# A change to a kernel

A Trainium2 kernel in raw Bass. Each change is traced through the code before it is run; then its result is given, and at the end why.

## The inputs

From the reference program:

~~~python
kernel_name = 'mk_vit_tower_postln_d1_tok_img1024_r4_6b3ebd'
~~~

The reference program's inputs, by name, type and shape:

~~~text
x: float32 [16, 3, 96, 96]
L0_tok_W_lin: float32 [256, 768]
L0_tok_b_lin: float32 [256]
L0_tok_class_token: float32 [1, 1, 256]
L0_tok_position_embeddings: float32 [1, 37, 256]
L0_attn_Wq: float32 [256, 1024]
L0_attn_Wk: float32 [256, 1024]
L0_attn_Wv: float32 [256, 512]
L0_attn_Wa: float32 [256, 8]
L0_attn_Wb: float32 [256, 8]
L0_attn_Wg: float32 [256, 512]
L0_attn_Wo: float32 [512, 256]
L0_attn_A_log: float32 [8]
L0_attn_dt_bias: float32 [8]
L0_attn_conv_q: float32 [1024, 4]
L0_attn_conv_k: float32 [1024, 4]
L0_attn_conv_v: float32 [512, 4]
L0_attn_o_norm_w: float32 [64]
L0_ffn_weight_q: int8 [256, 256]
L0_ffn_weight_scale: float32 [256]
L0_ffn_bias: float32 [256]
~~~

## The kernel

This version passes the check below. Parts that the changes do not touch are left out, as marked.

~~~python
from contextlib import ExitStack
import numpy as np
import concourse.bass as bass
from concourse import mybir
F32 = mybir.dt.float32
BF16 = mybir.dt.bfloat16
I8 = mybir.dt.int8
I32 = mybir.dt.int32
ALU = mybir.AluOpType
ACT = mybir.ActivationFunctionType
AX = mybir.AxisListType
P = 128
NSEQ, T, TP = 16, 37, 40
NT = NSEQ * TP
SPT = 3
TT = SPT * TP
NTILE = -(-NSEQ // SPT)
NTP = NTILE * TT
D = 256
DC = D // P
NF = 6
NPATCH = T - 1
H, KD, VD = 8, 128, 64
NPAIR = H // 2
KS = 4
BL = 10
NB = TP // BL
HSEQ = NSEQ // 2
HTOK = HSEQ * T
HALF = SPT * TT
EPS_NORM2 = 1e-12
EPS_RMS = 1e-5
EPS_LN = 1e-5
EPS_Q = 1e-6
MAGIC = 12582912.0
NR = (BL - 1) * (BL - 1)
TRI = 2 * BL
C_ID = 0
C_IDB = C_ID + P
C_ME = C_IDB + NT
C_MD = C_ME + NT
C_BO = C_MD + NT
C_LOC = C_BO + TT
C_TI = C_LOC + BL
C_END = C_TI + 2 * NTILE * BL
PART = 32
KPART = 2 * PART + H
def tiles_of(half):
    return [(n, min(TT, NT - n * TT), (n - half * SPT) * TT) for n in range(half * SPT, (half + 1) * SPT)]
ZEROED = 1 + 2 * 5 + 2 + 4 + 4
def first(pair):
    return isinstance(pair, int) and pair == 0
def rows_of(n):
    return min(TT, NT - n * TT)
def vit_layer(nc, xT, wlin, wq, wk, wv, wg, wab, wo, pos, vecs, taps, adt, onw, consts, sels, wffn, fvec, out):
    with ExitStack() as ctx:
        def sb(name, shape, dt=F32):
            return ctx.enter_context(nc.sbuf_tensor(name, shape, dt))
        def bank(name, dt=F32):
            return ctx.enter_context(nc.psum_tensor(name, [P, 2048 // mybir.dt.size(dt)], dt))
        def sem(name):
            return ctx.enter_context(nc.semaphore(name))
# ... lines 63 to 75 left out
        wo_sb = sb("wo_sb", [P, NPAIR, D])
        wf8 = sb("wf8", [P, DC * D // 4], I32)
        wf = sb("wf", [P, DC, D], BF16)
        fv_sb = sb("fv_sb", [TT, 2, D])
        idb16 = sb("idb16", [P, P], BF16)
        hT = sb("hT", [P, DC, NTP])
# ... lines 82 to 95 left out
        XPW = KS - 1 + NT
# ... lines 97 to 109 left out
        mhalf_c = sb("mhalf_c", [TT, 2 * NTILE])
# ... lines 111 to 114 left out
        EM = [EMs[:, h, :, :] for h in range(2)]
# ... lines 116 to 124 left out
        ZP = [ZPs[:, h, :, :, :] for h in range(2)]
        R = sb("R", [TT, NTILE, 2, VD])
# ... lines 127 to 133 left out
        OT = sb("OT", [P, NPAIR * NT])
# ... lines 135 to 139 left out
        h1, h1b = [tiles_in(x_sb[:, :, :].rearrange("p f n -> p (f n)"), j) for j in range(2)]
        hr = tiles_in(wlin_sb[:, :, :].rearrange("p f n -> p (f n)"))
        x2 = tiles_in(EMs[:, :, :, :].rearrange("p h m t -> p (h m t)"))
        res = sb("res", [TT, NTILE, D])
        f2 = tiles_in(ZPs[:, :, :, :, :].rearrange("p h n m t -> p (h n m t)"))
        st1 = sb("st1", [TT, NTILE, 6])
        mv1 = sb("mv1", [TT, NTILE, 2])
        rs1 = sb("rs1", [TT, NTILE])
        amax = sb("amax", [TT, NTILE])
        qs = sb("qs", [TT, NTILE])
        rqs = sb("rqs", [TT, NTILE])
        hq = sb("hq", [TT, NTILE, D], BF16)
        hqT = sb("hqT", [P, NTILE, DC, TT], BF16)
        st2 = sb("st2", [TT, NTILE, 6])
        mv2 = sb("mv2", [TT, NTILE, 2])
        ve = sb("ve", [TT, 2, NTILE])
        rs2 = sb("rs2", [TT, NTILE])
        nm1 = sb("nm1", [TT, NTILE])
        nmr = sb("nmr", [TT, NTILE])
        hello = sb("hello", [P, 1])
        ident = cst[:, C_ID:C_ID + P]
# ... lines 161 to 167 left out
        PA = [bank("PA0"), bank("PA1")]
        PS = [bank("PS0"), bank("PS1")]
        PR = ctx.enter_context(nc.psum_tensor("PR", [P, 2, 512], F32))
        PRF = PR[:, :, :].rearrange("p b n -> p (b n)")
        PQ = NTILE * NR
        PYV = ctx.enter_context(nc.psum_tensor("PYV", [P, 2, 512], F32))
        PY = [PYV[:, 0, :], PYV[:, 1, :]]
        PX = [PA[0], PA[1], PS[0], PS[1]]
        PSB = [PR[:, n, :].bitcast(BF16) for n in range(2)]
# ... lines 177 to 184 left out
        zeroed = sem("zeroed")
# ... lines 186 to 218 left out
        zp_copied = sem("zp_copied")
# ... lines 220 to 222 left out
        gate_silu = sem("gate_silu")
        osq_done = sem("osq_done")
        o_step = sem("o_step")
        og_made = sem("og_made")
# ... lines 227 to 229 left out
        ot_copied = sem("ot_copied")
        wo_ready = sem("wo_ready")
        ln1_step = sem("ln1_step")
        h1_made = sem("h1_made")
        q_step = sem("q_step")
        hr_made = sem("hr_made")
        hqT_made = sem("hqT_made")
        ffn_step = sem("ffn_step")
        ln2_step = sem("ln2_step")
        rs1_made = sem("rs1_made")
        h1b_made = sem("h1b_made")
        rs2_made = sem("rs2_made")
        nmr_made = sem("nmr_made")
        nm1_made = sem("nm1_made")
        hq_made = sem("hq_made")
        res_made = sem("res_made")
        x1_done = sem("x1_done")
        qT_done = sem("qT_done")
        ffn_done = sem("ffn_done")
        stored = sem("stored")
# ... lines 250 to 252 left out
        def _(sp):
            for j in range(NF):
                sp.dma_start(x_sb[:, j, :], xT[j]).then_inc(patch_loaded[j], 16)
                sp.dma_start(wlin_sb[:, j, :], wlin[j]).then_inc(patch_loaded[j], 16)
            sp.dma_start(cst[:, :], consts).then_inc(cst_loaded, 16)
            sp.dma_start(wg_sb[:, :], wg).then_inc(wg_loaded, 16)
            with sp.Fori(1, NPAIR) as q:
                sp.wait_ge(proj_done, q * 10 - 10 + 4)
                sp.dma_start(wk_sb[:, :, :], wk[bass.ds(q, 1)].rearrange("a p c n -> (a p) c n")).then_inc(wk_loaded, 16)
                sp.wait_ge(proj_done, q * 10 - 10 + 8)
                sp.dma_start(wq_sb[:, :, :], wq[bass.ds(q, 1)].rearrange("a p c n -> (a p) c n")).then_inc(wq_loaded, 16)
                sp.wait_ge(proj_done, q * 10)
                sp.dma_start(wv_sb[:, :, :], wv[bass.ds(q, 1)].rearrange("a p c n -> (a p) c n")).then_inc(wv_loaded, 16)
            for n in range(NTILE):
                r = rows_of(n)
                sp.wait_ge(res_made, n + 1)
                sp.dma_start(out[n * TT:n * TT + r, :], res[0:r, n, :]).then_inc(stored, 16)
            sp.wait_ge(stored, 16 * NTILE)
        @block.gpsimd
        def _(gp):
            gp.memset(hT[:, :, :], 0.0).then_inc(zeroed, 1)
            for c in range(5):
                gp.memset(xp[c][:, :], 0.0).then_inc(zeroed, 1)
                gp.memset(kqv[c][:, NT:], 0.0).then_inc(zeroed, 1)
            for h in range(2):
                gp.memset(qsq[h][:, NT:], 0.0).then_inc(zeroed, 1)
            for h in range(2):
                gp.memset(Xd[h][:, NT:], 0.0).then_inc(zeroed, 1)
                gp.memset(EM[h][:, :, NT:], 0.0).then_inc(zeroed, 1)
            gp.memset(half_c[:, :], 0.5).then_inc(zeroed, 1)
            gp.memset(mhalf_c[:, :], -0.5).then_inc(zeroed, 1)
            gp.memset(ones[:, :], 1.0).then_inc(zeroed, 1)
            gp.memset(parts[:, :], 0.0).then_inc(zeroed, 1)
            gp.wait_ge(cst_loaded, 16)
            gp.wait_ge(zeroed, ZEROED)
            def off_diagonal(h, v):
                gp.wait_ge(scores_read, v * 8 + 2 * h + 2)
                gp.tensor_tensor(EM[h][:, 0, 0:NT], Xf[h][:, :], mask_e, ALU.mult).then_inc(et_made, 1)
            def k_norm(v):
                gp.wait_ge(blk_step, v * 6 + 3)
                gp.tensor_tensor(kn[:, :], n2[:, :], half_c[:, :], ALU.pow).then_inc(kn_made, 1)
            def o_scale(h, u):
                gp.wait_ge(o_step, u * 4 + 2 * h + 2)
                gp.tensor_tensor(onrm[h][:, :], omean[h][:, :], mhalf_c[:, 0:NTILE], ALU.pow).then_inc(onrm_made, 1)
                gp.wait_ge(onrm_made, u * 2 + h + 1)
                gp.wait_ge(og_made, u * 2 + h + 1)
                gp.tensor_tensor(ogn[:, :, h, :], og[h][:, :, :],
                                 onrm[h][:, :].unsqueeze(2).broadcast_to([TT, NTILE, VD]),
                                 ALU.mult).then_inc(ogn_made, 1)
            def body(u, v):
                if v is not None:
                    off_diagonal(0, v)
                    off_diagonal(1, v)
                    k_norm(v)
                if u is not None:
                    o_scale(0, u)
                    o_scale(1, u)
            body(None, 0)
            with gp.Fori(0, NPAIR - 1) as p:
                body(p, p + 1)
            body(NPAIR - 1, None)
            gp.wait_ge(tail_loaded, 16 * 4)
            for n in range(NTILE + 2):
                if n < NTILE:
                    r = rows_of(n)
                    gp.wait_ge(ln1_step, 3 * n + 3)
                    gp.tensor_tensor(rs1[0:r, n:n + 1], ve[0:r, 0, n:n + 1], mhalf_c[0:r, 0:1], ALU.pow).then_inc(rs1_made, 1)
                if 1 <= n <= NTILE:
                    m = n - 1
                    r = rows_of(m)
                    gp.wait_ge(h1_made, m + 1)
                    gp.tensor_tensor(h1b[0:r, m, :], h1[0:r, m, :], fv_sb[0:r, 1, :], ALU.add).then_inc(h1b_made, 1)
                if n >= 2:
                    m = n - 2
                    r = rows_of(m)
                    gp.wait_ge(ln2_step, 3 * m + 3)
                    gp.tensor_tensor(rs2[0:r, m:m + 1], ve[0:r, 1, m:m + 1], mhalf_c[0:r, 0:1], ALU.pow).then_inc(rs2_made, 1)
        @block.scalar
        def _(act):
# ... lines 332 to 344 left out
            def copy_xp(c, half, w):
                act.wait_ge(proj_done, w * 10 + 2 * c + half + 1)
                if not first(w):
                    act.wait_ge(conv_tap[c], w * 3)
                dst = xp[c][:, KS - 1:XPW].rearrange("p (n t) -> p n t", t=TP)
                act.activation(dst[:, half * HSEQ:(half + 1) * HSEQ, 0:T],
                               PA[half][:, 0:HTOK].rearrange("p (n t) -> p n t", t=T),
                               ACT.Copy).then_inc(xp_copied, 1)
            def tap0(c, w):
                act.wait_ge(xp_copied, w * 10 + 2 * c + 2)
                if not first(w):
                    act.wait_ge(silu_done[c], w)
                act.activation(conv[c][:, 0:NT], xp[c][:, 0:NT], ACT.Copy,
                               scale=tap_sb[:, bass.ds(w * (5 * KS) + c * KS, 1)]).then_inc(conv0_made[c], 1)
            def silu(c, w):
                act.wait_ge(conv_tap[c], w * 3 + 3)
                if not first(w):
                    if c < 4:
                        act.wait_ge(scores_done, w * 8 - 2 + 2 * (c % 2))
                    else:
                        act.wait_ge(vtrans_done, w * 2)
                act.activation(kqv[c][:, 0:NT], conv[c][:, 0:NT], ACT.Silu).then_inc(silu_done[c], 1)
# ... lines 367 to 371 left out
            def gate_half(half, u):
                act.wait_ge(gate_done, u * 2 + half + 1)
                act.activation(gate[:, half * SPT:(half + 1) * SPT, :],
                               PA[half][0:TT, 0:SPT * 2 * VD].rearrange("p (n v) -> p n v", v=2 * VD),
                               ACT.Silu).then_inc(gate_silu, 1)
            def copy_zp(h, j, u):
                act.wait_ge(zp_done, u * 6 + 3 * h + j + 1)
                act.activation(ZP[h][:, 2 * j:2 * j + 2, :, :].rearrange("p n m t -> p (n m t)"),
                               PS[(3 * h + j) % 2][0:TT, 0:4 * TT], ACT.Copy).then_inc(zp_copied, 1)
            def square_o(h, u):
                act.wait_ge(solve_done, u * 8 + 6 + h + 1)
                act.activation(osq[h][:, :, :].rearrange("p n v -> p (n v)"), PY[h][0:TT, 0:NTILE * VD],
                               ACT.Square).then_inc(osq_done, 1)
            def copy_ot(half, u):
                act.wait_ge(otrans_done, u * 2 + half + 1)
                n = HALF if half == 0 else NT - HALF
                act.activation(OT[:, bass.ds(u * NT + half * HALF, n)], PA[half][:, 0:n],
                               ACT.Copy).then_inc(ot_copied, 1)
            act.wait_ge(small_loaded, 16 * 5)
            act.activation(expA[:, :], adt_sb[:, 0:1], ACT.Exp).then_inc(alpha_act, 1)
            act.wait_ge(zeroed, ZEROED)
            copy_xp(0, 0, 0)
            copy_xp(0, 1, 0)
# ... lines 395 to 421 left out
            def body(u, v, w):
                U, V, W = u is not None, v is not None, w is not None
                if W: copy_xp(0, 0, w)
                if U: copy_zp(0, 0, u)
                if U: copy_zp(0, 1, u)
                if W: copy_xp(0, 1, w)
                if U: copy_zp(0, 2, u)
                if U: copy_zp(1, 0, u)
                if V: silu(2, v)
                if U: copy_zp(1, 1, u)
                if U: copy_zp(1, 2, u)
                if V: square_q(0, v)
                if W: tap0(0, w)
                if V: silu(3, v)
                if W: copy_xp(1, 0, w)
                if V: square_q(1, v)
                if W: copy_xp(1, 1, w)
                if V: silu(4, v)
                if W: tap0(1, w)
                if W: copy_xp(2, 0, w)
                if W: copy_xp(2, 1, w)
                if W: tap0(2, w)
                if U: square_o(0, u)
                if U: square_o(1, u)
                if U: gate_half(0, u)
                if U: gate_half(1, u)
                if W: silu(0, w)
                if W: copy_xp(3, 0, w)
                if W: copy_xp(3, 1, w)
                if W: tap0(3, w)
                if W: silu(1, w)
                if W: copy_xp(4, 0, w)
                if W: copy_xp(4, 1, w)
                if U: copy_ot(0, u)
                if U: copy_ot(1, u)
                if W: tap0(4, w)
# ... lines 458 to 461 left out
            body(NPAIR - 1, None, None)
            for n in range(NTILE + 3):
                if n < NTILE:
                    r = rows_of(n)
                    act.wait_ge(ln1_step, 3 * n + 3)
                    act.wait_ge(nm1_made, n + 1)
                    act.activation(h1[0:r, n, :], PX[n % 4][0:r, 0:D], ACT.Identity, bias=nm1[0:r, n:n + 1],
                                   scale=rs1[0:r, n:n + 1]).then_inc(h1_made, 1)
                if 1 <= n <= NTILE:
                    m = n - 1
                    r = rows_of(m)
                    act.wait_ge(q_step, 3 * m + 3)
                    act.activation(hr[0:r, m, :], h1[0:r, m, :], ACT.Copy, bias=MAGIC, scale=rqs[0:r, m:m + 1]).then_inc(hr_made, 1)
                    act.wait_ge(hr_made, m + 1)
                    act.activation(hq[0:r, m, :], hr[0:r, m, :], ACT.Copy, bias=-MAGIC).then_inc(hq_made, 1)
                if n >= 3:
                    m = n - 3
                    r = rows_of(m)
                    act.wait_ge(nmr_made, m + 1)
                    act.activation(res[0:r, m, :], x2[0:r, m, :], ACT.Identity, bias=nmr[0:r, m:m + 1],
                                   scale=rs2[0:r, m:m + 1]).then_inc(res_made, 1)
        @block.vector
        def _(dve):
            dve.wait_ge(small_loaded, 16 * 5)
            for m in range(DC):
                dve.tensor_scalar(posb[:, m, :], pos_sb[:, m, 1:T], vec_sb[:, 0, m:m + 1], None, ALU.add).then_inc(h_step, 1)
            dve.tensor_tensor(clsp[:, :], vec_sb[:, 1, :], pos_sb[:, :, 0], ALU.add).then_inc(h_step, 1)
            dve.wait_ge(zeroed, ZEROED)
            dve.wait_ge(h_step, 3)
            hv = hT[:, :, 0:NT].rearrange("p c (n t) -> p c n t", t=TP)
# ... lines 492 to 634 left out
            def y_round(h, j, u):
                dve.wait_ge(solve_done, u * 8 + 2 * j + h + 1)
                dve.tensor_tensor(y[h][:, :, :], R[:, :, h, :],
                                  PY[h][0:TT, 0:NTILE * VD].rearrange("p (n v) -> p n v", v=VD),
                                  ALU.subtract).then_inc(y_made, 1)
            def o_gate(h, u):
                dve.wait_ge(osq_done, u * 2 + h + 1)
                dve.wait_ge(gate_silu, u * 2 + 2)
                dve.tensor_tensor(og[h][:, :, :], PY[h][0:TT, 0:NTILE * VD].rearrange("p (n v) -> p n v", v=VD),
                                  gate[:, :, h * VD:(h + 1) * VD], ALU.mult).then_inc(og_made, 1)
# ... lines 645 to 652 left out
            def body(u, v, w):
                U, V, W = u is not None, v is not None, w is not None
# ... lines 655 to 705 left out
            body(NPAIR - 2, NPAIR - 1, None)
            dve.wait_ge(tail_loaded, 16 * 4)
            dve.tensor_scalar(wo_sb[:, :, :], wo_sb[:, :, :], onw_sb[:, 0:1], None, ALU.mult).then_inc(wo_ready, 1)
            dve.tensor_copy(wf[:, :, :].rearrange("p c n -> p (c n)"), wf8[:, :].bitcast(I8)).then_inc(wo_ready, 1)
            dve.tensor_copy(idb16[:, :], ident).then_inc(wo_ready, 1)
            body(NPAIR - 1, None, None)
            def stats(n):
                r = rows_of(n)
                dve.wait_ge(x1_done, n + 1)
                dve.bn_stats(st1[0:r, n, :], PX[n % 4][0:r, 0:D]).then_inc(ln1_step, 1)
                dve.wait_ge(ln1_step, 3 * n + 1)
                dve.bn_aggr(mv1[0:r, n, :], st1[0:r, n, :]).then_inc(ln1_step, 1)
                dve.wait_ge(ln1_step, 3 * n + 2)
                dve.tensor_scalar(ve[0:r, 0, n:n + 1], mv1[0:r, n, 1:2], EPS_LN, None, ALU.add).then_inc(ln1_step, 1)
            def centre(n, mv, rs, nm, made, done):
                r = rows_of(n)
                dve.wait_ge(made, n + 1)
                dve.scalar_tensor_tensor(nm[0:r, n:n + 1], mv[0:r, n, 0:1], -1.0, rs[0:r, n:n + 1],
                                         ALU.mult, ALU.mult).then_inc(done, 1)
            def q_scale(n):
                r = rows_of(n)
                dve.wait_ge(h1_made, n + 1)
                dve.tensor_reduce(amax[0:r, n:n + 1], h1[0:r, n, :], AX.X, ALU.max, apply_absolute_value=True).then_inc(q_step, 1)
                dve.wait_ge(q_step, 3 * n + 1)
                dve.tensor_scalar(qs[0:r, n:n + 1], amax[0:r, n:n + 1], EPS_Q, 1.0 / 127.0, ALU.max, ALU.mult).then_inc(q_step, 1)
                dve.wait_ge(q_step, 3 * n + 2)
                dve.reciprocal(rqs[0:r, n:n + 1], qs[0:r, n:n + 1]).then_inc(q_step, 1)
            def clip(n):
                r = rows_of(n)
                dve.wait_ge(qT_done, n + 1)
                dve.tensor_scalar(hqT[:, n, :, 0:r], PSB[n % 2][:, 0:DC * TT].rearrange("p (c t) -> p c t", c=DC)[:, :, 0:r],
                                  -128.0, 127.0, ALU.max, ALU.min).then_inc(hqT_made, 1)
            def ln2(n):
                r = rows_of(n)
                dve.wait_ge(ffn_done, n + 1)
                dve.scalar_tensor_tensor(f2[0:r, n, :], PY[n % 2][0:r, 0:D], qs[0:r, n:n + 1], fv_sb[0:r, 0, :],
                                         ALU.mult, ALU.mult).then_inc(ffn_step, 1)
                dve.wait_ge(ffn_step, 2 * n + 1)
                dve.wait_ge(h1b_made, n + 1)
                dve.tensor_tensor(x2[0:r, n, :], f2[0:r, n, :], h1b[0:r, n, :], ALU.add).then_inc(ffn_step, 1)
                dve.wait_ge(ffn_step, 2 * n + 2)
                dve.bn_stats(st2[0:r, n, :], x2[0:r, n, :]).then_inc(ln2_step, 1)
                dve.wait_ge(ln2_step, 3 * n + 1)
                dve.bn_aggr(mv2[0:r, n, :], st2[0:r, n, :]).then_inc(ln2_step, 1)
                dve.wait_ge(ln2_step, 3 * n + 2)
                dve.tensor_scalar(ve[0:r, 1, n:n + 1], mv2[0:r, n, 1:2], EPS_LN, None, ALU.add).then_inc(ln2_step, 1)
            for n in range(NTILE + 4):
                if n < NTILE:
                    stats(n)
                if 1 <= n <= NTILE:
                    centre(n - 1, mv1, rs1, nm1, rs1_made, nm1_made)
                if 2 <= n <= NTILE + 1:
                    clip(n - 2)
                if 1 <= n <= NTILE:
                    q_scale(n - 1)
                if 2 <= n <= NTILE + 1:
                    ln2(n - 2)
                if 3 <= n <= NTILE + 2:
                    centre(n - 3, mv2, rs2, nmr, rs2_made, nmr_made)
        @block.tensor
        def _(pe):
            for j in range(NF):
                pe.wait_ge(patch_loaded[j], 32)
                for m in range(DC):
                    for half in range(2):
                        n = HSEQ * NPATCH
                        mm = pe.matmul((PA, PS)[m][half][:, 0:n], wlin_sb[:, j, m * P:(m + 1) * P],
                                       x_sb[:, j, half * n:(half + 1) * n], start=(j == 0), stop=(j == NF - 1))
            mm.then_inc(patch_done, 1)
            w_of = ((wk_sb, 0), (wk_sb, 1), (wq_sb, 0), (wq_sb, 1), (wv_sb, 0))
            landed = (wk_loaded, wk_loaded, wq_loaded, wq_loaded, wv_loaded)
            read = [None, None]
            def take(half, sem, value):
                if read[half] is not None:
                    pe.wait_ge(*read[half])
                read[half] = (sem, value)
            def project(c, half, w):
                if half == 0:
                    pe.wait_ge(landed[c], w * 16 + 16)
                wt, h = w_of[c]
                take(half, xp_copied, w * 10 + 2 * c + half + 1)
                for k in range(DC):
                    mm = pe.matmul(PA[half][:, 0:HTOK], wt[:, k, h * KD:(h + 1) * KD],
                                   hT[:, k, 0:NT].rearrange("p (n t) -> p n t", t=TP)[:, half * HSEQ:(half + 1) * HSEQ, 0:T],
                                   start=(k == 0), stop=(k == DC - 1))
                mm.then_inc(proj_done, 1)
            def gates(half, u):
                take(half, gate_silu, u * 2 + half + 1)
                for i, (n, _, _) in enumerate(tiles_of(half)):
                    for k in range(DC):
                        mm = pe.matmul(PA[half][0:TT, i * 2 * VD:(i + 1) * 2 * VD], hT[:, k, n * TT:(n + 1) * TT],
                                       wg_sb[:, bass.ds((u * DC + k) * (2 * VD), 2 * VD)], start=(k == 0), stop=(k == DC - 1))
                mm.then_inc(gate_done, 1)
# ... lines 799 to 842 left out
            def scores(k, v, u):
                q, h, half = k // 4, (k // 2) % 2, k % 2
                if k >= 2:
                    pe.wait_ge(scores_read, v * 8 + k - 1)
                elif u is not None:
                    pe.wait_ge(zp_copied, u * 6 + 5 + k)
                if half == 0:
                    pe.wait_ge(silu_done[2 * q + h], v + 1)
                    if q:
                        pe.wait_ge(silu_done[h], v + 1)
                for n, cols, off in tiles_of(half):
                    mm = pe.matmul(PS[k % 2][0:TT, off:off + cols], kT[h][:, n * TT:(n + 1) * TT],
                                   (kT, qT)[q][h][:, n * TT:n * TT + cols], start=True, stop=True)
                mm.then_inc(scores_done, 1)
# ... lines 857 to 861 left out
            def zp(h, j, u):
                i = 3 * h + j
                if j == 0:
                    pe.wait_ge(t0_made, u * 2 + h + 1)
                    pe.wait_ge(et_made, u * 2 + h + 1)
                if i < 2:
                    pe.wait_ge(scores_read, u * 8 + 8)
                else:
                    pe.wait_ge(zp_copied, u * 6 + i - 1)
                for n in (2 * j, 2 * j + 1):
                    mm = pe.matmul(PS[i % 2][0:TT, (n % 2) * 2 * TT:(n % 2 + 1) * 2 * TT], T0[h][:, n * TT:(n + 1) * TT],
                                   EM[h][:, :, n * TT:(n + 1) * TT], start=True, stop=True)
                mm.then_inc(zp_done, 1)
            def solve(h, j, u):
                if j == 0:
                    pe.wait_ge(zp_copied, u * 6 + 3 * h + 3)
                    pe.wait_ge(r_made, u * 4 + 4)
                else:
                    pe.wait_ge(y_made, u * 6 + 2 * (j - 1) + h + 1)
                for n in range(NTILE):
                    mm = pe.matmul(PY[h][0:TT, n * VD:(n + 1) * VD], ZP[h][:, n, 1 if j == NB - 1 else 0, :],
                                   y[h][:, n, :] if j else R[:, n, h, :], start=True, stop=True)
                mm.then_inc(solve_done, 1)
            def o_trans(half, u):
                pe.wait_ge(ogn_made, u * 2 + 2)
                take(half, ot_copied, u * 2 + half + 1)
                for n, cols, off in tiles_of(half):
                    mm = pe.transpose(PA[half][:, off:off + cols],
                                      ogn[0:cols, n, :, :].rearrange("p h v -> p (h v)"), cst[0:cols, C_ID:C_ID + cols])
                mm.then_inc(otrans_done, 1)
            def body(u, v, w):
                U, V, W = u is not None, v is not None, w is not None
                if V: spread_alpha(0, v)
                if W: project(0, 0, w)
                if U: zp(0, 0, u)
                if V: spread_alpha(1, v)
                if U: zp(0, 1, u)
                if W: project(0, 1, w)
                if U: zp(0, 2, u)
                if U: zp(1, 0, u)
                if U: solve(0, 0, u)
                if U: zp(1, 1, u)
                if U: zp(1, 2, u)
                if W: project(1, 0, w)
                if V: scores(0, v, u)
                if V: scores(1, v, u)
                if U: solve(1, 0, u)
                if V: scores(2, v, u)
                if U: solve(0, 1, u)
                if V: scores(3, v, u)
                if W: project(1, 1, w)
                if U: solve(1, 1, u)
                if V: scores(4, v, u)
                if V: scores(5, v, u)
                if W: project(2, 0, w)
                if U: solve(0, 2, u)
                if V: scores(6, v, u)
                if W: project(2, 1, w)
                if U: solve(1, 2, u)
                if V: q_norm(v)
                if V: scores(7, v, u)
                if V: v_trans(0, v)
                if V: v_trans(1, v)
                if U: solve(0, 3, u)
                if V: replicate(0, v)
                if V: replicate(1, v)
                if U: solve(1, 3, u)
                if U: gates(0, u)
                if U: gates(1, u)
                if W: project(3, 0, w)
                if W: project(3, 1, w)
                if W: project(4, 0, w)
                if W: project(4, 1, w)
                if U: o_trans(0, u)
                if U: o_trans(1, u)
# ... lines 937 to 942 left out
            body(NPAIR - 1, None, None)
            pe.wait_ge(wo_ready, 3)
            pe.wait_ge(ot_copied, 2 * NPAIR)
            def attn_out(n):
                r = rows_of(n)
                if n >= 4:
                    pe.wait_ge(h1_made, n - 3)
                for k in range(NPAIR):
                    pe.matmul(PX[n % 4][0:r, 0:D], OT[:, k * NT + n * TT:k * NT + n * TT + r], wo_sb[:, k, :],
                              start=(k == 0), stop=False)
                for c in range(DC):
                    mm = pe.matmul(PX[n % 4][0:r, c * P:(c + 1) * P], hT[:, c, n * TT:n * TT + r], ident,
                                   start=False, stop=(c == DC - 1))
                mm.then_inc(x1_done, 1)
            def q_trans(n):
                r = rows_of(n)
                pe.wait_ge(hq_made, n + 1)
                if n >= 2:
                    pe.wait_ge(hqT_made, n - 1)
                for c in range(DC):
                    mm = pe.transpose(PSB[n % 2][:, c * TT:c * TT + r], hq[0:r, n, c * P:(c + 1) * P], idb16[0:r, 0:r])
                mm.then_inc(qT_done, 1)
            def ffn(n):
                r = rows_of(n)
                pe.wait_ge(hqT_made, n + 1)
                if n >= 2:
                    pe.wait_ge(ffn_step, 2 * (n - 2) + 1)
                for c in range(DC):
                    mm = pe.matmul(PY[n % 2][0:r, 0:D], hqT[:, n, c, 0:r], wf[:, c, :], start=(c == 0), stop=(c == DC - 1))
                mm.then_inc(ffn_done, 1)
            for n in range(4):
                attn_out(n)
            for n in range(NTILE):
                q_trans(n)
                if n + 4 < NTILE:
                    attn_out(n + 4)
                ffn(n)
def constants():
# ... lines 981 to 985 left out
    c[0:TT, C_IDB:C_IDB + NT] = np.tile(np.eye(TT), (1, NTILE))[:, 0:NT]
    c[0:TT, C_ME:C_ME + NT] = np.tile(~own, (1, NTILE))[:, 0:NT]
    c[0:TT, C_MD:C_MD + NT] = np.tile(own, (1, NTILE))[:, 0:NT]
    c[0:TT, C_BO:C_BO + TT] = own
    c[0:TT, C_LOC:C_LOC + BL] = loc[:, None] == np.arange(BL)[None]
    c[0:TT, C_TI:C_TI + 2 * NTILE * BL] = np.tile(loc[:, None] == np.arange(BL)[None], (1, 2 * NTILE))
# ... lines 992 to 999 left out
def kernel(**inputs):
# ... lines 1001 to 1027 left out
    args = [nc.dram_tensor(k, v.shape, mybir.dt.from_np(v.dtype), kind="ExternalInput").ap() for k, v in arrays.items()]
    out = nc.dram_tensor("out_slots", (NT, D), F32, kind="ExternalOutput").ap()
# ... lines 1030 to 1033 left out
~~~

## The check

Each version is built for the chip and then run in the instruction-level simulator with its race detector on. The run must end, and the outputs must be finite and agree with the reference within bounds. A version can fail by a data race, a semaphore race, a deadlock, NaN or inf, wrong values, a read of memory that it has not written, or a refusal by the build. The simulator fills memory that was never written with NaN and refuses most reads of bytes that still belong to an earlier tile. The race detector takes semaphore waits and drains, with what follows from them, as order. Queue order serves between TensorE's matmuls and transposes, except in the row-tile case below; on another engine it does not order a compute instruction's write after an earlier compute instruction's read, whatever the distance. It also counts as data races, when nothing orders them, two engines on one PSUM bank and 32-partition quadrant, reads included; two matmuls from different row tiles of one tiling mode into one bank and quadrant; and two Pool instructions in which different Q7 cores both read or both write the same 16 partitions, the cores being counted from each operand's start partition. A wait on an engine's compute instruction covers its earlier compute instructions. Most reads of SBUF or PSUM bytes last written under another tensor's name are refused, padding included.

## Change 1, to the kernel above

~~~diff
--- before.py
+++ after.py
@@ -45,11 +45,15 @@
 C_END = C_TI + 2 * NTILE * BL
 PART = 32
 KPART = 2 * PART + H
+LN_STEPS = 2 * SPT + 1
+Q_STEPS = SPT + 2
 def tiles_of(half):
     return [(n, min(TT, NT - n * TT), (n - half * SPT) * TT) for n in range(half * SPT, (half + 1) * SPT)]
-ZEROED = 1 + 2 * 5 + 2 + 4 + 4
+ZEROED = 2 + 2 * 5 + 2 + 4 + 4
 def first(pair):
     return isinstance(pair, int) and pair == 0
+def last(pair):
+    return isinstance(pair, int) and pair == NPAIR - 1
 def rows_of(n):
     return min(TT, NT - n * TT)
 def vit_layer(nc, xT, wlin, wq, wk, wv, wg, wab, wo, pos, vecs, taps, adt, onw, consts, sels, wffn, fvec, out):
@@ -131,7 +135,7 @@
         onrm = [sb(f"onrm{h}", [TT, NTILE]) for h in range(2)]
         og = [sb(f"og{h}", [TT, NTILE, VD]) for h in range(2)]
         ogn = sb("ogn", [TT, NTILE, 2, VD])
-        OT = sb("OT", [P, NPAIR * NT])
+        OT = sb("OT", [P, NPAIR * NTP])
         zflat = ZPs[0:H, :, :, :, :].rearrange("p h n m t -> p (h n m t)")
         zabs, zexp, zln, zpos = [zflat[:, j * NT:(j + 1) * NT] for j in range(4)]
         zsp = Xf[0][0:H, :]
@@ -172,8 +176,13 @@
         PQ = NTILE * NR
         PYV = ctx.enter_context(nc.psum_tensor("PYV", [P, 2, 512], F32))
         PY = [PYV[:, 0, :], PYV[:, 1, :]]
-        PX = [PA[0], PA[1], PS[0], PS[1]]
-        PSB = [PR[:, n, :].bitcast(BF16) for n in range(2)]
+        def in_group(banks, n):
+            i = n % SPT
+            return banks[i // 2][0:TT, (i % 2) * D:(i % 2 + 1) * D]
+        PX = [in_group(PA, n) if n < SPT else in_group((PR[:, 0, :], PR[:, 1, :]), n) for n in range(NTILE)]
+        PF = [in_group(PY, n) for n in range(NTILE)]
+        PQT = [PS[n // SPT][:, :].bitcast(BF16)[:, (n % SPT) * DC * TT:(n % SPT + 1) * DC * TT]
+               .rearrange("p (c t) -> p c t", c=DC) for n in range(NTILE)]
         small_loaded = sem("small_loaded")
         cst_loaded = sem("cst_loaded")
         sel_loaded = sem("sel_loaded")
@@ -263,14 +272,18 @@
                 sp.dma_start(wq_sb[:, :, :], wq[bass.ds(q, 1)].rearrange("a p c n -> (a p) c n")).then_inc(wq_loaded, 16)
                 sp.wait_ge(proj_done, q * 10)
                 sp.dma_start(wv_sb[:, :, :], wv[bass.ds(q, 1)].rearrange("a p c n -> (a p) c n")).then_inc(wv_loaded, 16)
-            for n in range(NTILE):
-                r = rows_of(n)
-                sp.wait_ge(res_made, n + 1)
-                sp.dma_start(out[n * TT:n * TT + r, :], res[0:r, n, :]).then_inc(stored, 16)
-            sp.wait_ge(stored, 16 * NTILE)
+            tiled = out[0:NT // TT * TT, :].rearrange("(n p) d -> p n d", p=TT)
+            sp.wait_ge(res_made, SPT)
+            sp.dma_start(tiled[:, 0:SPT, :], res[:, 0:SPT, :]).then_inc(stored, 16)
+            sp.wait_ge(res_made, NTILE - 1)
+            sp.dma_start(tiled[:, SPT:NTILE - 1, :], res[:, SPT:NTILE - 1, :]).then_inc(stored, 16)
+            sp.wait_ge(res_made, NTILE)
+            sp.dma_start(out[(NTILE - 1) * TT:NT, :], res[0:rows_of(NTILE - 1), NTILE - 1, :]).then_inc(stored, 16)
+            sp.wait_ge(stored, 16 * 3)
         @block.gpsimd
         def _(gp):
             gp.memset(hT[:, :, :], 0.0).then_inc(zeroed, 1)
+            gp.memset(OT[:, :].rearrange("p (k t) -> p k t", t=NTP)[:, :, NT:], 0.0).then_inc(zeroed, 1)
             for c in range(5):
                 gp.memset(xp[c][:, :], 0.0).then_inc(zeroed, 1)
                 gp.memset(kqv[c][:, NT:], 0.0).then_inc(zeroed, 1)
@@ -312,21 +325,20 @@
                 body(p, p + 1)
             body(NPAIR - 1, None)
             gp.wait_ge(tail_loaded, 16 * 4)
-            for n in range(NTILE + 2):
-                if n < NTILE:
-                    r = rows_of(n)
-                    gp.wait_ge(ln1_step, 3 * n + 3)
-                    gp.tensor_tensor(rs1[0:r, n:n + 1], ve[0:r, 0, n:n + 1], mhalf_c[0:r, 0:1], ALU.pow).then_inc(rs1_made, 1)
-                if 1 <= n <= NTILE:
-                    m = n - 1
-                    r = rows_of(m)
-                    gp.wait_ge(h1_made, m + 1)
-                    gp.tensor_tensor(h1b[0:r, m, :], h1[0:r, m, :], fv_sb[0:r, 1, :], ALU.add).then_inc(h1b_made, 1)
-                if n >= 2:
-                    m = n - 2
-                    r = rows_of(m)
-                    gp.wait_ge(ln2_step, 3 * m + 3)
-                    gp.tensor_tensor(rs2[0:r, m:m + 1], ve[0:r, 1, m:m + 1], mhalf_c[0:r, 0:1], ALU.pow).then_inc(rs2_made, 1)
+            def deviation(g, norm):
+                step, rs, made = ((ln1_step, rs1, rs1_made), (ln2_step, rs2, rs2_made))[norm]
+                gp.wait_ge(step, (g + 1) * LN_STEPS)
+                gp.tensor_tensor(rs[:, g * SPT:(g + 1) * SPT], ve[:, norm, g * SPT:(g + 1) * SPT],
+                                 mhalf_c[:, 0:SPT], ALU.pow).then_inc(made, 1)
+            def with_bias(n):
+                gp.wait_ge(h1_made, n + 1)
+                gp.tensor_tensor(h1b[:, n, :], h1[:, n, :], fv_sb[:, 1, :], ALU.add).then_inc(h1b_made, 1)
+            deviation(0, 0)
+            deviation(1, 0)
+            for n in range(NTILE):
+                with_bias(n)
+            deviation(0, 1)
+            deviation(1, 1)
         @block.scalar
         def _(act):
             act.dma_start(pos_sb[:, :, :], pos).then_inc(small_loaded, 16)
@@ -371,6 +383,8 @@
                 act.activation(qsq[h][:, 0:NT], qT[h][:, 0:NT], ACT.Square).then_inc(sq_done, 1)
             def gate_half(half, u):
                 act.wait_ge(gate_done, u * 2 + half + 1)
+                if last(u):
+                    act.wait_ge(og_made, u * 2)
                 act.activation(gate[:, half * SPT:(half + 1) * SPT, :],
                                PA[half][0:TT, 0:SPT * 2 * VD].rearrange("p (n v) -> p n v", v=2 * VD),
                                ACT.Silu).then_inc(gate_silu, 1)
@@ -385,7 +399,7 @@
             def copy_ot(half, u):
                 act.wait_ge(otrans_done, u * 2 + half + 1)
                 n = HALF if half == 0 else NT - HALF
-                act.activation(OT[:, bass.ds(u * NT + half * HALF, n)], PA[half][:, 0:n],
+                act.activation(OT[:, bass.ds(u * NTP + half * HALF, n)], (PS if last(u) else PA)[half][:, 0:n],
                                ACT.Copy).then_inc(ot_copied, 1)
             act.wait_ge(small_loaded, 16 * 5)
             act.activation(expA[:, :], adt_sb[:, 0:1], ACT.Exp).then_inc(alpha_act, 1)
@@ -459,27 +473,44 @@
             with act.Fori(0, NPAIR - 2) as p:
                 body(p, p + 1, p + 2)
             body(NPAIR - 2, NPAIR - 1, None)
-            body(NPAIR - 1, None, None)
-            for n in range(NTILE + 3):
-                if n < NTILE:
-                    r = rows_of(n)
-                    act.wait_ge(ln1_step, 3 * n + 3)
-                    act.wait_ge(nm1_made, n + 1)
-                    act.activation(h1[0:r, n, :], PX[n % 4][0:r, 0:D], ACT.Identity, bias=nm1[0:r, n:n + 1],
-                                   scale=rs1[0:r, n:n + 1]).then_inc(h1_made, 1)
-                if 1 <= n <= NTILE:
-                    m = n - 1
-                    r = rows_of(m)
-                    act.wait_ge(q_step, 3 * m + 3)
-                    act.activation(hr[0:r, m, :], h1[0:r, m, :], ACT.Copy, bias=MAGIC, scale=rqs[0:r, m:m + 1]).then_inc(hr_made, 1)
-                    act.wait_ge(hr_made, m + 1)
-                    act.activation(hq[0:r, m, :], hr[0:r, m, :], ACT.Copy, bias=-MAGIC).then_inc(hq_made, 1)
-                if n >= 3:
-                    m = n - 3
-                    r = rows_of(m)
-                    act.wait_ge(nmr_made, m + 1)
-                    act.activation(res[0:r, m, :], x2[0:r, m, :], ACT.Identity, bias=nmr[0:r, m:m + 1],
-                                   scale=rs2[0:r, m:m + 1]).then_inc(res_made, 1)
+            gate_half(0, NPAIR - 1)
+            gate_half(1, NPAIR - 1)
+            for h in range(2):
+                for j in range(3):
+                    copy_zp(h, j, NPAIR - 1)
+            square_o(0, NPAIR - 1)
+            square_o(1, NPAIR - 1)
+            copy_ot(0, NPAIR - 1)
+            copy_ot(1, NPAIR - 1)
+            def norm1(n):
+                act.wait_ge(nm1_made, n // SPT + 1)
+                act.activation(h1[:, n, :], PX[n], ACT.Identity, bias=nm1[:, n:n + 1],
+                               scale=rs1[:, n:n + 1]).then_inc(h1_made, 1)
+            def rounded(n):
+                act.wait_ge(q_step, (n // SPT + 1) * Q_STEPS)
+                act.activation(hr[:, n, :], h1[:, n, :], ACT.Copy, bias=MAGIC, scale=rqs[:, n:n + 1]).then_inc(hr_made, 1)
+            def integers(n):
+                act.wait_ge(hr_made, n + 1)
+                act.activation(hq[:, n, :], hr[:, n, :], ACT.Copy, bias=-MAGIC).then_inc(hq_made, 1)
+            def norm2(n):
+                act.wait_ge(nmr_made, n // SPT + 1)
+                act.activation(res[:, n, :], x2[:, n, :], ACT.Identity, bias=nmr[:, n:n + 1],
+                               scale=rs2[:, n:n + 1]).then_inc(res_made, 1)
+            for n in range(SPT):
+                norm1(n)
+            for g in range(2):
+                t = g * SPT
+                rounded(t)
+                rounded(t + 1)
+                integers(t)
+                rounded(t + 2)
+                integers(t + 1)
+                integers(t + 2)
+                if g == 0:
+                    for n in range(SPT, NTILE):
+                        norm1(n)
+            for n in range(NTILE):
+                norm2(n)
         @block.vector
         def _(dve):
             dve.wait_ge(small_loaded, 16 * 5)
@@ -703,65 +734,74 @@
             body(None, 0, 1)
             with dve.Fori(0, NPAIR - 2) as p:
                 body(p, p + 1, p + 2)
-            body(NPAIR - 2, NPAIR - 1, None)
             dve.wait_ge(tail_loaded, 16 * 4)
             dve.tensor_scalar(wo_sb[:, :, :], wo_sb[:, :, :], onw_sb[:, 0:1], None, ALU.mult).then_inc(wo_ready, 1)
             dve.tensor_copy(wf[:, :, :].rearrange("p c n -> p (c n)"), wf8[:, :].bitcast(I8)).then_inc(wo_ready, 1)
             dve.tensor_copy(idb16[:, :], ident).then_inc(wo_ready, 1)
-            body(NPAIR - 1, None, None)
-            def stats(n):
-                r = rows_of(n)
-                dve.wait_ge(x1_done, n + 1)
-                dve.bn_stats(st1[0:r, n, :], PX[n % 4][0:r, 0:D]).then_inc(ln1_step, 1)
-                dve.wait_ge(ln1_step, 3 * n + 1)
-                dve.bn_aggr(mv1[0:r, n, :], st1[0:r, n, :]).then_inc(ln1_step, 1)
-                dve.wait_ge(ln1_step, 3 * n + 2)
-                dve.tensor_scalar(ve[0:r, 0, n:n + 1], mv1[0:r, n, 1:2], EPS_LN, None, ALU.add).then_inc(ln1_step, 1)
-            def centre(n, mv, rs, nm, made, done):
-                r = rows_of(n)
-                dve.wait_ge(made, n + 1)
-                dve.scalar_tensor_tensor(nm[0:r, n:n + 1], mv[0:r, n, 0:1], -1.0, rs[0:r, n:n + 1],
-                                         ALU.mult, ALU.mult).then_inc(done, 1)
-            def q_scale(n):
-                r = rows_of(n)
-                dve.wait_ge(h1_made, n + 1)
-                dve.tensor_reduce(amax[0:r, n:n + 1], h1[0:r, n, :], AX.X, ALU.max, apply_absolute_value=True).then_inc(q_step, 1)
-                dve.wait_ge(q_step, 3 * n + 1)
-                dve.tensor_scalar(qs[0:r, n:n + 1], amax[0:r, n:n + 1], EPS_Q, 1.0 / 127.0, ALU.max, ALU.mult).then_inc(q_step, 1)
-                dve.wait_ge(q_step, 3 * n + 2)
-                dve.reciprocal(rqs[0:r, n:n + 1], qs[0:r, n:n + 1]).then_inc(q_step, 1)
-            def clip(n):
-                r = rows_of(n)
-                dve.wait_ge(qT_done, n + 1)
-                dve.tensor_scalar(hqT[:, n, :, 0:r], PSB[n % 2][:, 0:DC * TT].rearrange("p (c t) -> p c t", c=DC)[:, :, 0:r],
-                                  -128.0, 127.0, ALU.max, ALU.min).then_inc(hqT_made, 1)
-            def ln2(n):
-                r = rows_of(n)
-                dve.wait_ge(ffn_done, n + 1)
-                dve.scalar_tensor_tensor(f2[0:r, n, :], PY[n % 2][0:r, 0:D], qs[0:r, n:n + 1], fv_sb[0:r, 0, :],
-                                         ALU.mult, ALU.mult).then_inc(ffn_step, 1)
-                dve.wait_ge(ffn_step, 2 * n + 1)
-                dve.wait_ge(h1b_made, n + 1)
-                dve.tensor_tensor(x2[0:r, n, :], f2[0:r, n, :], h1b[0:r, n, :], ALU.add).then_inc(ffn_step, 1)
-                dve.wait_ge(ffn_step, 2 * n + 2)
-                dve.bn_stats(st2[0:r, n, :], x2[0:r, n, :]).then_inc(ln2_step, 1)
-                dve.wait_ge(ln2_step, 3 * n + 1)
-                dve.bn_aggr(mv2[0:r, n, :], st2[0:r, n, :]).then_inc(ln2_step, 1)
-                dve.wait_ge(ln2_step, 3 * n + 2)
-                dve.tensor_scalar(ve[0:r, 1, n:n + 1], mv2[0:r, n, 1:2], EPS_LN, None, ALU.add).then_inc(ln2_step, 1)
-            for n in range(NTILE + 4):
-                if n < NTILE:
-                    stats(n)
-                if 1 <= n <= NTILE:
-                    centre(n - 1, mv1, rs1, nm1, rs1_made, nm1_made)
-                if 2 <= n <= NTILE + 1:
-                    clip(n - 2)
-                if 1 <= n <= NTILE:
-                    q_scale(n - 1)
-                if 2 <= n <= NTILE + 1:
-                    ln2(n - 2)
-                if 3 <= n <= NTILE + 2:
-                    centre(n - 3, mv2, rs2, nmr, rs2_made, nmr_made)
+            body(NPAIR - 2, NPAIR - 1, None)
+            for j in range(NB - 1):
+                y_round(0, j, NPAIR - 1)
+                y_round(1, j, NPAIR - 1)
+            for h in range(2):
+                o_norm(h, NPAIR - 1)
+                o_gate(h, NPAIR - 1)
+            def group(g):
+                return range(g * SPT, (g + 1) * SPT)
+            def moments(g, norm, step):
+                st, mv = ((st1, mv1), (st2, mv2))[norm]
+                for i, n in enumerate(group(g)):
+                    dve.wait_ge(step, g * LN_STEPS + i + 1)
+                    dve.bn_aggr(mv[:, n, :], st[:, n, :]).then_inc(step, 1)
+                dve.wait_ge(step, g * LN_STEPS + 2 * SPT)
+                dve.tensor_scalar(ve[:, norm, g * SPT:(g + 1) * SPT], mv[:, g * SPT:(g + 1) * SPT, 1],
+                                  EPS_LN, None, ALU.add).then_inc(step, 1)
+            def stats(g):
+                for n in group(g):
+                    dve.wait_ge(x1_done, n + 1)
+                    dve.bn_stats(st1[:, n, :], PX[n]).then_inc(ln1_step, 1)
+                moments(g, 0, ln1_step)
+            def centre(g, mv, rs, nm, made, done):
+                t = slice(g * SPT, (g + 1) * SPT)
+                dve.wait_ge(made, g + 1)
+                dve.scalar_tensor_tensor(nm[:, t], mv[:, t, 0], -1.0, rs[:, t], ALU.mult, ALU.mult).then_inc(done, 1)
+            def q_scale(g):
+                t = slice(g * SPT, (g + 1) * SPT)
+                for n in group(g):
+                    dve.wait_ge(h1_made, n + 1)
+                    dve.tensor_reduce(amax[:, n:n + 1], h1[:, n, :], AX.X, ALU.max, apply_absolute_value=True).then_inc(q_step, 1)
+                dve.wait_ge(q_step, g * Q_STEPS + SPT)
+                dve.tensor_scalar(qs[:, t], amax[:, t], EPS_Q, 1.0 / 127.0, ALU.max, ALU.mult).then_inc(q_step, 1)
+                dve.wait_ge(q_step, g * Q_STEPS + SPT + 1)
+                dve.reciprocal(rqs[:, t], qs[:, t]).then_inc(q_step, 1)
+            def clip(g):
+                for n in group(g):
+                    dve.wait_ge(qT_done, n + 1)
+                    dve.tensor_scalar(hqT[:, n, :, :], PQT[n], -128.0, 127.0, ALU.max, ALU.min).then_inc(hqT_made, 1)
+            def ln2(g):
+                for n in group(g):
+                    dve.wait_ge(ffn_done, n + 1)
+                    dve.scalar_tensor_tensor(f2[:, n, :], PF[n], qs[:, n:n + 1], fv_sb[:, 0, :],
+                                             ALU.mult, ALU.mult).then_inc(ffn_step, 1)
+                for i, n in enumerate(group(g)):
+                    dve.wait_ge(ffn_step, g * 2 * SPT + i + 1)
+                    dve.wait_ge(h1b_made, n + 1)
+                    dve.tensor_tensor(x2[:, n, :], f2[:, n, :], h1b[:, n, :], ALU.add).then_inc(ffn_step, 1)
+                for i, n in enumerate(group(g)):
+                    dve.wait_ge(ffn_step, g * 2 * SPT + SPT + i + 1)
+                    dve.bn_stats(st2[:, n, :], x2[:, n, :]).then_inc(ln2_step, 1)
+                moments(g, 1, ln2_step)
+            stats(0)
+            stats(1)
+            centre(0, mv1, rs1, nm1, rs1_made, nm1_made)
+            centre(1, mv1, rs1, nm1, rs1_made, nm1_made)
+            q_scale(0)
+            clip(0)
+            q_scale(1)
+            ln2(0)
+            clip(1)
+            centre(0, mv2, rs2, nmr, rs2_made, nmr_made)
+            ln2(1)
+            centre(1, mv2, rs2, nmr, rs2_made, nmr_made)
         @block.tensor
         def _(pe):
             for j in range(NF):
@@ -884,9 +924,12 @@
                 mm.then_inc(solve_done, 1)
             def o_trans(half, u):
                 pe.wait_ge(ogn_made, u * 2 + 2)
-                take(half, ot_copied, u * 2 + half + 1)
+                if last(u):
+                    pe.wait_ge(zp_copied, u * 6 + 6)
+                else:
+                    take(half, ot_copied, u * 2 + half + 1)
                 for n, cols, off in tiles_of(half):
-                    mm = pe.transpose(PA[half][:, off:off + cols],
+                    mm = pe.transpose((PS if last(u) else PA)[half][:, off:off + cols],
                                       ogn[0:cols, n, :, :].rearrange("p h v -> p (h v)"), cst[0:cols, C_ID:C_ID + cols])
                 mm.then_inc(otrans_done, 1)
             def body(u, v, w):
@@ -940,43 +983,63 @@
                 body(p, p + 1, p + 2)
             read[:] = [(conv0_made[4], NPAIR), (conv0_made[4], NPAIR)]
             body(NPAIR - 2, NPAIR - 1, None)
-            body(NPAIR - 1, None, None)
             pe.wait_ge(wo_ready, 3)
-            pe.wait_ge(ot_copied, 2 * NPAIR)
-            def attn_out(n):
-                r = rows_of(n)
-                if n >= 4:
-                    pe.wait_ge(h1_made, n - 3)
-                for k in range(NPAIR):
-                    pe.matmul(PX[n % 4][0:r, 0:D], OT[:, k * NT + n * TT:k * NT + n * TT + r], wo_sb[:, k, :],
-                              start=(k == 0), stop=False)
+            def attn_out(n, pairs):
+                if 0 in pairs:
+                    for c in range(DC):
+                        pe.matmul(PX[n][:, c * P:(c + 1) * P], hT[:, c, n * TT:(n + 1) * TT], ident,
+                                  start=(c == 0 and n % SPT % 2 == 0), stop=False)
+                for k in pairs:
+                    mm = pe.matmul(PX[n], OT[:, k * NTP + n * TT:k * NTP + (n + 1) * TT], wo_sb[:, k, :],
+                                   start=False, stop=(k == NPAIR - 1))
+                return mm
+            early = range(NPAIR - 1)
+            u = NPAIR - 1
+            gates(0, u)
+            gates(1, u)
+            pe.wait_ge(ot_copied, 2 * u)
+            pe.wait_ge(gate_silu, 2 * u + 2)
+            for n in range(SPT):
+                attn_out(n, early)
+            zp(0, 0, u)
+            zp(0, 1, u)
+            zp(0, 2, u)
+            zp(1, 0, u)
+            solve(0, 0, u)
+            zp(1, 1, u)
+            zp(1, 2, u)
+            attn_out(SPT, early)
+            solve(1, 0, u)
+            solve(0, 1, u)
+            attn_out(SPT + 1, early)
+            solve(1, 1, u)
+            solve(0, 2, u)
+            attn_out(SPT + 2, early)
+            solve(1, 2, u)
+            solve(0, 3, u)
+            solve(1, 3, u)
+            o_trans(0, u)
+            o_trans(1, u)
+            for n in range(NTILE):
+                pe.wait_ge(ot_copied, 2 * u + n // SPT + 1)
+                attn_out(n, (u,)).then_inc(x1_done, 1)
+            def q_trans(n):
+                pe.wait_ge(hq_made, n + 1)
                 for c in range(DC):
-                    mm = pe.matmul(PX[n % 4][0:r, c * P:(c + 1) * P], hT[:, c, n * TT:n * TT + r], ident,
-                                   start=False, stop=(c == DC - 1))
-                mm.then_inc(x1_done, 1)
-            def q_trans(n):
-                r = rows_of(n)
-                pe.wait_ge(hq_made, n + 1)
-                if n >= 2:
-                    pe.wait_ge(hqT_made, n - 1)
-                for c in range(DC):
-                    mm = pe.transpose(PSB[n % 2][:, c * TT:c * TT + r], hq[0:r, n, c * P:(c + 1) * P], idb16[0:r, 0:r])
+                    mm = pe.transpose(PQT[n][:, c, :], hq[:, n, c * P:(c + 1) * P], idb16[0:TT, 0:TT])
                 mm.then_inc(qT_done, 1)
             def ffn(n):
-                r = rows_of(n)
                 pe.wait_ge(hqT_made, n + 1)
-                if n >= 2:
-                    pe.wait_ge(ffn_step, 2 * (n - 2) + 1)
+                if n >= SPT:
+                    pe.wait_ge(ffn_step, SPT)
                 for c in range(DC):
-                    mm = pe.matmul(PY[n % 2][0:r, 0:D], hqT[:, n, c, 0:r], wf[:, c, :], start=(c == 0), stop=(c == DC - 1))
+                    mm = pe.matmul(PF[n], hqT[:, n, c, :], wf[:, c, :], start=(c == 0), stop=(c == DC - 1))
                 mm.then_inc(ffn_done, 1)
-            for n in range(4):
-                attn_out(n)
-            for n in range(NTILE):
-                q_trans(n)
-                if n + 4 < NTILE:
-                    attn_out(n + 4)
-                ffn(n)
+            for g in range(2):
+                for n in range(g * SPT, (g + 1) * SPT):
+                    q_trans(n)
+                for n in range(g * SPT, (g + 1) * SPT):
+                    ffn(n)
 def constants():
     c = np.zeros((P, C_END), np.float32)
     r = np.arange(TT)
~~~

### Trace

1. The hunks in order.
 - Constants: `LN_STEPS` = 7, `Q_STEPS` = 5, `ZEROED` up by one, `last(pair)` added.
 - `OT` widened from `NPAIR * NT` to `NPAIR * NTP`.
 - `PX`, `PF` and `PQT` replace `PX[n % 4]`, `PY[n % 2]` and `PSB`: several tiles share one bank of PA, PR, PY or PS.
 - SP: six stores become three; `stored` target is 48.
 - Pool: memset of the OT padding; tail pow and bias adds become per group and full height.
 - ACT: `gate_half` waits `og_made` on the last pair; `copy_ot` reads PS there and indexes by NTP; the tail is regrouped.
 - DVE: the `wo_ready` work moves before `body(NPAIR - 2, NPAIR - 1, None)`; last pair written out; tail by groups of three.
 - PE: the last `o_trans` goes to PS; last pair interleaved with `attn_out` over early pairs; tail regrouped.

2. Counts: NT = 640, TT = 120, NTILE = 6, NTP = 720, NPAIR = 4. The Pool memsets give hT 1, OT 1, xp/kqv 10, qsq 2, Xd/EM 4 and constants 4, a total of 22. `ZEROED = 2 + 2 * 5 + 2 + 4 + 4` is 22, so the count agrees.

3. Do the new full-height rows of tile 5 have writers? hT is memset whole, and its columns 640:720 remain 0. The OT padding of each pair (80 columns) is set by `gp.memset(OT[...][:, :, NT:], 0.0)`, and `copy_ot` writes 360 + 280 = 640 columns per pair at `u * NTP + half * HALF`. Rows 40:120 of PX[5] are therefore 0; the variance is 0 plus EPS_LN, h1 is 0, and amax is lifted to EPS_Q. No NaN appears. ACT waits `zeroed` before its copies, and PE's OT reads come after ACT's `ot_copied`, so the memset is ordered too.

4. Accumulation in the shared banks. PX[0] is PA0 columns 0:256, PX[1] PA0 256:512, PX[2] PA1 0:256; PX[3], PX[4] and PX[5] lie likewise in PR bank 0, bank 0 and bank 1. `start=(c == 0 and n % SPT % 2 == 0)` fires for n = 0, 2, 3, 5. The Trainium skill's PSUM page says a starting matmul clears the bits of the whole bank on the written quadrants, so n = 1 and n = 4 find clear bits, overwrite first and then add. The later `attn_out(n, (u,))` has no start and adds. The sums hold.

5. Is PA free for `attn_out(0, early)`? `gates` wrote it, and PE waits `pe.wait_ge(gate_silu, 2 * u + 2)`, value 8, after ACT read both halves. OT for pairs 0..2 is there by `ot_copied` 6. PR for tiles 3..5 is written after `solve(0, 0, u)`, which waits `r_made` 16, and after zp, which waits `t0_made` 8. The readers of `replicate` and `v_trans` are left out; the printed waits cover DVE work before those increments.

6. Can the last pair deadlock? `gate_half(0, 3)` waits `og_made` 6, which DVE reaches in body(2, 3, None) from PE work of the same body. PE then waits `gate_silu` 8, which needs only that and `gate_done` 7 and 8, already issued. DVE posts `wo_ready` 3 before that body, depending only on `tail_loaded`; the issue of those loads is left out. No cycle shows. `o_trans` on PS waits `zp_copied` 24, after all copies out of PS.

7. The end of attention: does `stats` meet PE on a bank? PE runs
`pe.wait_ge(ot_copied, 2 * u + n // SPT + 1)` and `attn_out(n, (u,)).then_inc(x1_done, 1)`.
For n = 0 the wait is 7; for n = 1 it is 7 again, already met, and for n = 2 the same. DVE runs `dve.wait_ge(x1_done, n + 1)` and `dve.bn_stats(st1[:, n, :], PX[n])`. With x1_done = 1, DVE reads PA0 columns 0:256 on partitions 0:120. PE's next matmul writes PX[1], PA0 columns 256:512, partitions 0:120. Same bank, same four quadrants, different engines.

8. Does anything order that pair? For PE before DVE, the read of tile 0 would need `x1_done` 2, but it waits for 1. For DVE before PE, the write of tile 1 would have to wait on `ln1_step` or something after it; PE waits only `ot_copied`. The later `x1_done` 2 wait on DVE comes after the read. So the accesses are unordered on every schedule. Disjoint columns do not help: the PSUM page has collisions by bank and quadrant, and the check counts them, reads included. The old code gave each of four tiles in flight its own bank and made a reuse wait for `h1_made`; that separation is gone.

9. The same pattern elsewhere. PX[3] and PX[4] share PR bank 0: at `x1_done` 4 DVE reads tile 3 while PE may write tile 4. In the quantised transpose, PQT[0..2] all lie in PS0; `clip` reads PQT[0] at `qT_done` 1 while `q_trans(1)` waits only `hq_made` 2. In the FFN, PF[0] and PF[1] share PY[0]; ln2's read at `ffn_done` 1 has no order against `ffn(1)`, which waits `hqT_made` 2, posted earlier by DVE's clip.

10. The remaining tail. ACT's `norm1` waits `nm1_made`, posted after both `stats` groups on DVE, so ACT and DVE do not meet on PX. `ffn(3)` onward waits `ffn_step` 3, after all three reads of the first group. `LN_STEPS` 7 is 3 stats, 3 aggregates and 1 add; `Q_STEPS` 5 is 3 + 1 + 1; the waits match. The stores split 600 rows as [120, 5, 256] and 40 rows, with `stored` reaching 48. h1, hr, x2 and f2 keep their tensors' names.

11. Weighing: values, counts and buffers look sound, and no deadlock is visible. The bank sharing between PE's next tile and DVE's read of the last one is certain, first at PA0 with `bn_stats` of tile 0 against `attn_out(1, (u,))`. The forecast is a data race of the PSUM-bank kind.

Verdict before the run: it fails with a data race (chance of passing: 4 in 100).

### Result

The version failed with a data race.

~~~text
PsumBankConflict: PSUM bank conflict (core 0): DVE READ(PA0) and the earlier PE WRITE(PA0) both use PSUM bank 0, partitions 0-31, and nothing orders them: the earlier instruction is PE instruction #656 and engine DVE is only synchronized with PE instructions through #655.
Prior Instruction I-2402 :  PE Matmult wait:S[ot_copied]>=7 out=[dt.float32@PA0_set+256:[[512, 120], [1, 256]]] in=[dt.float32@wo_sb_set+768:[[1024, 128], [1, 256]], dt.float32@OT_set+2280:[[2880, 128], [1, 120]]] start_tensor_calc=False stop_tensor_calc=True tile_size=(128, 128) tile_position=(0, 0)  update:S[x1_done]++1
Current Instruction I-1439 : DVE BNStats wait:S[x1_done]>=1 out=[dt.float32@st1_set:[[36, 120], [1, 6]]] in=[dt.float32@PA0_set:[[512, 120], [1, 256]]]  update:S[ln1_step]++1
~~~

## Trying a fix

Step 7 found it: DVE's `bn_stats` at `x1_done` 1 against PE #656, tile 1's matmul at `PA0_set+256`, DVE knowing PE only through #655. Each group's reads must wait for its last write; step 9's `clip` and `ln2` need that too.

~~~diff
--- before.py
+++ after.py
@@ -758,5 +758,5 @@
             def stats(g):
                 for n in group(g):
-                    dve.wait_ge(x1_done, n + 1)
+                    dve.wait_ge(x1_done, (g + 1) * SPT)
                     dve.bn_stats(st1[:, n, :], PX[n]).then_inc(ln1_step, 1)
                 moments(g, 0, ln1_step)
@@ -776,9 +776,9 @@
             def clip(g):
                 for n in group(g):
-                    dve.wait_ge(qT_done, n + 1)
+                    dve.wait_ge(qT_done, (g + 1) * SPT)
                     dve.tensor_scalar(hqT[:, n, :, :], PQT[n], -128.0, 127.0, ALU.max, ALU.min).then_inc(hqT_made, 1)
             def ln2(g):
                 for n in group(g):
-                    dve.wait_ge(ffn_done, n + 1)
+                    dve.wait_ge(ffn_done, (g + 1) * SPT)
                     dve.scalar_tensor_tensor(f2[:, n, :], PF[n], qs[:, n:n + 1], fv_sb[:, 0, :],
                                              ALU.mult, ALU.mult).then_inc(ffn_step, 1)
~~~

The waits become 3 and 6, so every PE write to a group's banks precedes its DVE reads. The next group uses other banks, except PY, where `ffn(3)` already waits `ffn_step` 3. Later waits could deadlock, but PE issues each group's three producers without needing the delayed reads: `ffn(2)` needs only `clip(0)`, and `q_trans(5)` precedes `ffn(3)`. No semaphore total changes. A second fault in the tail, hidden by the early stop, is the remaining risk. Chance of passing: 87 in 100.

The patched version stopped with an error in the simulator.

~~~text
RuntimeError: I-2402: start=False matmul into PA0 outside an open accumulation group in that PSUM bank (none started, already stopped, or the data belongs to another group): missing start=True?
~~~

### A second try, on top of the first

The bank conflict is no longer reported; a second fault of the change now shows. I-2402, named in the first message, is the matmul of `attn_out(1, (u,))` into PA0 from column 256. Tiles 0 and 1 share PA0, and only tile 0 starts a group there. The early matmuls of tile 1 join that group with `start=False`, but `attn_out(0, (u,))` then passes `stop=(k == NPAIR - 1)`, true at `k` 3, which closes the bank's group before I-2402 arrives. Step 4 checked the starts, not the stops. Tiles 3 and 4 have the same slip in PR bank 0. The stop has to fall on the last tile of each bank: `n % SPT` of 1 or 2. A new start at tile 1 would discard its early sums.

~~~diff
--- before.py
+++ after.py
@@ -992,5 +992,5 @@
                 for k in pairs:
                     mm = pe.matmul(PX[n], OT[:, k * NTP + n * TT:k * NTP + (n + 1) * TT], wo_sb[:, k, :],
-                                   start=False, stop=(k == NPAIR - 1))
+                                   start=False, stop=(k == NPAIR - 1 and n % SPT > 0))
                 return mm
             early = range(NPAIR - 1)
~~~

Tiles 0 and 3 now leave their bank's group open, and tiles 1 and 4 close it; tiles 2 and 5 still start and stop their own. The waits for 3 and 6 put every read after those stops. No count or value changes. The risk is that the simulator wants a stop over tile 0's own columns, but tile 0's stop did close columns 256 onward, which points to bookkeeping by bank. A later fault in the tail also stays possible. Chance of passing: 84 in 100.

The patched version passed the check.

The pass confirms both parts: the reads wait for their group's PE writes, and shared banks are closed by their last tile; a chip was not tried. The patch cures the race; the moved stop only meets the simulator's rule and is no cure of anything that a chip would meet. "Each group's reads must wait for its last write" is too strong: for PA0, `x1_done` 2 is enough. The overlap of tile 2's matmul, in PA1, with those reads is given up, and likewise in the FFN. The `clip` and `ln2` waits were not tested alone.

## Why change 1 failed

By the stated check and the PSUM page of the Trainium skill, accesses of two engines to one bank and 32-partition quadrant conflict when nothing orders them, even at disjoint columns. Before the change, `PX[n % 4]`, `PSB[n % 2]` and `PY[n % 2]` gave neighbouring tiles different banks, and a reuse waited for `h1_made`, `hqT_made` or `ffn_step`.

The second rule comes from the simulator: for the matmuls of this kernel, one with `start=False` needs a group still open in its bank, and a stop closes that group for the bank's other columns too. The old `attn_out` opened and closed one group per tile, each tile with a bank to itself, so its stop could not touch a neighbour.

A chip could be harmed by the first fault: the page has a TensorE write at the same time as a VectorE read of that bank and quadrant raise `PSUM_COLLISION`; the run ends with status 1004, and the read mostly gets wrong data. Whether the two overlap in a given execution depends on timing; not run. The second is a rule of the check: the page gives the stop flag no observable effect on hardware.

The trace in hindsight. The forecast of a data race was right. Step 7 decided it, naming the exact pair, and step 8 showed that no wait orders it. Step 9's further pairs stand by the code, though no message reports them; the patched version orders them too.

Step 4 is right about the written bits but looked at `start` alone. Its "The sums hold" stands by those bits, but it and step 11's "values, counts and buffers look sound" missed the early stop, for which the simulator refuses the kernel once the race is gone. A detail of step 1 is false: only the tail pow becomes per group, while the bias adds stay one per tile (`with_bias(n)`); nothing later rests on it.

Steps 5 and 6 rested partly on left-out lines (readers of PR, the tail loads); the pass of the patched version bears them out as far as the check goes. The counts of steps 2, 3 and 10 agree with the printed code.

To carry over. When a change packs several output tiles into one PSUM bank, check that every access there by one engine and every access by another to the same quadrant, reads included, are ordered, one way or the other. A reader that waits only for its own tile is ordered against the next tile's write if that write waits for that reader; otherwise it has to wait for every write into the bank that does not wait for it, as in the patch. Where the tiles accumulate in one group, this simulator also wants the stop on the last matmul into the bank, not on each tile's last.
